# Causal attention, linear cross-attention, then two local-attention layers with gated MLP

A Trainium2 kernel in raw Bass, and a series of changes to it. Each change is traced through the code, then its result is given.

The kernel runs five instruction streams that meet only through semaphores. The tensor engine fills eight PSUM banks, and the scalar and vector engines evacuate them. Every fill of a bank has a running number n: `wait_free` asks that read[bank] has reached n before the fill, `wait_full` asks for full[bank] at n + 1 before the evacuation, and `wait_read` asks for read[bank] at n + 1. Fixed formulas (`use_s`, `use_t`, `use_z`, `use_q`, `use_v`, `use_k`) number the 32 attention units, and `take` numbers later uses onward from `count`. SP issues the loads and stores, and GPSIMD does the reciprocal square roots, the probability scaling and the adds of b2.

## The inputs

The reference program's inputs, by name, type and shape:

~~~text
x: float32 [4, 512, 256]
ctx_1024: float32 [4, 512, 256]
mask_BxS2_bk1: bool [4, 512]
L0_attn_W_Q: float32 [16, 64, 256]
L0_attn_W_K: float32 [16, 64, 256]
L0_attn_W_V: float32 [16, 64, 256]
L0_attn_W_O: float32 [16, 256, 64]
L0_xattn_Wq: float32 [256, 256]
L0_xattn_bq: float32 [256]
L0_xattn_Wk: float32 [256, 256]
L0_xattn_bk: float32 [256]
L0_xattn_Wv: float32 [256, 256]
L0_xattn_bv: float32 [256]
L0_xattn_Wo: float32 [256, 256]
L0_xattn_bo: float32 [256]
L0_ffn_wqkv: float32 [2, 256, 1536]
L0_ffn_q_scale: float32 [2, 64]
L0_ffn_k_scale: float32 [2, 64]
L0_ffn_wo: float32 [2, 512, 256]
L0_ffn_ln_g: float32 [2, 256]
L0_ffn_ln_b: float32 [2, 256]
L0_ffn_w1: float32 [2, 256, 1364]
L0_ffn_b1: float32 [2, 1364]
L0_ffn_w2: float32 [2, 682, 256]
L0_ffn_b2: float32 [2, 256]
~~~

## The kernel

This version passes the check below. Parts that the changes do not touch are left out, as marked.

~~~python
from contextlib import ExitStack
import numpy as np
import concourse.bass as bass
from concourse import mybir
F32 = mybir.dt.float32
U8 = mybir.dt.uint8
ALU = mybir.AluOpType
ACT = mybir.ActivationFunctionType
AX = mybir.AxisListType
P = 128
B, S, D = 4, 512, 256
T = S // P
E2 = D // P
AH, ADH = 16, 64
PAIRS = AH // 2
XH, XDH = 16, 16
DEPTH, FH, FDH = 2, 8, 64
INNER = FH * FDH
FPAIRS = FH // 2
HID = int(D * 4 * 2 / 3)
NF = 6
FT = -(-HID // NF)
FL = HID - FT * (NF - 1)
W = 128
QK_SCALE = 8.0
NEG = -1e30
LN_EPS = 1e-5
NORM_EPS = 1e-12
TRI = [P * (i + 1) for i in range(T)]
TRI_AT = [sum(TRI[:i]) for i in range(T + 1)]
KEYB = [S - P * j for j in range(T)]
KEYB_AT = [0, 512, 1024, 896]
T_TILES = ((0,), (1, 3), (2,))
LOC = 2 * P
LOC_N = P + LOC * (T - 1)
GELU_T = 2
def loc_at(w):
    return 0 if w == 0 else P + LOC * (w - 1)
# ... lines 39 to 61 left out
def build(nc, a, out, x2_dram):
    with ExitStack() as ctx:
        def sem(name):
            return ctx.enter_context(nc.semaphore(name))
        def sbt(stack, name, shape, dt=F32):
            return stack.enter_context(nc.sbuf_tensor(name, shape, dt))
        psum = [ctx.enter_context(nc.psum_tensor(f"psum{i}", [P, 512], F32)) for i in range(8)]
# ... lines 69 to 148 left out
        lneg = sbt(ctx, "lneg", [P, 2, 2, T])
        lden = sbt(ctx, "lden", [P, 2, 2, T])
        lrden = sbt(ctx, "lrden", [P, 2, 2, T])
        loT = sbt(ctx, "loT", [P, FPAIRS, S])
        hs = sbt(ctx, "hs", [P, T, P])
        hn = sbt(ctx, "hn", [P, T, D])
        hnT = sbt(ctx, "hnT", [P, E2, S])
        gl = sbt(ctx, "gl", [FT, GELU_T, S])
        hid = sbt(ctx, "hid", [FT, NF, S])
        ld_const, ld_xw, ld_wo = sem("ld_const"), sem("ld_xw"), sem("ld_wo")
        ld_ctx = [sem(f"ld_ctx{b}") for b in range(B)]
        ld_x = [sem(f"ld_x{b}") for b in range(B)]
        ld_qk, ld_v = sem("ld_qk"), sem("ld_v")
        set0 = sem("set0")
        ln_stats, ln_mv = sem("ln_stats"), sem("ln_mv")
        ln_eps, ln_rstd = sem("ln_eps"), sem("ln_rstd")
        ln_done = sem("ln_done")
        s_neg, s_rden = sem("s_neg"), sem("s_rden")
        s_exp, s_prob = sem("s_exp"), sem("s_prob")
        k_keep, k_min, k_fin, k_ss, k_rec, k_done = (
# ... lines 169 to 175 left out
            sem(n) for n in ("ld_rot", "ld_small", "ld_wqkv", "ld_lwo", "ld_w1", "ld_w2"))
        set1 = sem("set1")
        l_tab, l_ss, l_ssm, l_neg, l_rden = (
            sem(n) for n in ("l_tab", "l_ss", "l_ssm", "l_neg", "l_rden"))
        l_sq, l_exp = sem("l_sq"), sem("l_exp")
        l_q, l_kadd, l_rn, l_k, l_prob = (sem(n) for n in ("l_q", "l_kadd", "l_rn", "l_k", "l_prob"))
        hs_ld = sem("hs_ld")
        f_stats, f_mv, f_hn = sem("f_stats"), sem("f_mv"), sem("f_hn")
        f_eps, f_rstd, f_b2 = sem("f_eps"), sem("f_rstd"), sem("f_b2")
        x2_ld = [sem(f"x2_ld{b}") for b in range(B)]
        fin_done, out_st = sem("fin_done"), sem("out_st")
        passed_v, passed_p = sem("passed_v"), sem("passed_p")
        NU = PAIRS * B
        def use_s(u, h, k):
            return k, 2 * u + h
        def use_t(u, h, k):
            n = 3 * h + k
            return 3 + n % 2, 3 * u + (B + n // 2)
        def use_z(u):
            return 5, u
        def use_q(u):
            return 6, 2 * u
        def use_v(u):
            return 6, 2 * u + 1
        def use_k(u):
            return 7, u
        count = [2 * NU] * 3 + [B + 3 * NU] * 2 + [NU, 2 * NU, NU]
        plan = {}
        def take(key, bank):
            plan[key] = (bank, count[bank])
            count[bank] += 1
        for b in range(B):
            for tp in range(2):
                take(("wo", b, tp), (2 * b + tp) % 3)
        for b in range(B):
            for t in range(T):
# ... lines 212 to 228 left out
        NLU = B * FPAIRS
# ... lines 230 to 232 left out
        def turn(key, which):
            take(key, banks[which][turns[which] % len(banks[which])])
            turns[which] += 1
        def plan_q(b, t):
            if t == 0:
                turn(("hT", b, 0), "t")
                turn(("hT", b, 1), "t")
            for what in "vqk":
                turn((what, b, t), "g")
        def plan_tqk(b, t):
            turn(("Tq", b, t), "t")
            turn(("Tk", b, t), "t")
        def plan_s(u):
            for h in range(2):
                take(("S", u, h, 0), 0)
                take(("S", u, h, 1), 1)
# ... lines 249 to 286 left out
        def lay(key, l):
            bank, n = plan[key]
            return bank, l * per_layer[bank] + (base[bank] + n)
        def wait_free(pe, use):
            bank, n = use
            if not (isinstance(n, int) and n == 0):
                pe.wait_ge(read[bank], n)
            return psum[bank]
        def wait_full(eng, use):
            bank, n = use
            eng.wait_ge(full[bank], n + 1)
            return psum[bank]
        def wait_read(eng, use):
            bank, n = use
            eng.wait_ge(read[bank], n + 1)
        def pass_wait(eng, passed):
            eng.sem_inc(passed, 1)
        def frows(f):
            return FT if f < NF - 1 else FL
        def x2_back(b):
            flat = lqz[:, b // 2, 2 * (b % 2):2 * (b % 2) + 2, :, :].rearrange("p a h s -> p (a h s)")
            return flat[:, 0:T * D].rearrange("p (t e) -> p t e", e=D)
        block = ctx.enter_context(nc.Block())
        @block.sync
        def _(sp):
            for name, t in (("c_ident", ident), ("c_causal", causal), ("c_local", local)):
                sp.dma_start(t[:, :], a[name]).then_inc(ld_const, 16)
            for b in range(B):
                sp.dma_start(x[:, b, :, :], a["x"][b].rearrange("(t p) e -> p t e", p=P)).then_inc(ld_x[b], 16)
            sp.dma_start(wst[:, 0:2], a["w_pairs"][0, :, 0:2]).then_inc(ld_qk, 16)
            sp.dma_start(wst[:, 2], a["w_pairs"][0, :, 2]).then_inc(ld_v, 16)
            sp.dma_start(woT[:, :, :], a["attn_wo"].rearrange("(k p) e -> p k e", p=P)).then_inc(ld_wo, 16)
            for t, src in ((xwq, "xwq"), (xwkv, "xwkv"), (xwo, "xwo")):
                sp.dma_start(t[:, :, :], a[src].rearrange("(k p) e -> p k e", p=P)).then_inc(ld_xw, 16)
            sp.dma_start(xbkv[:, :], a["xbkv"].partition_broadcast(P)).then_inc(ld_xw, 16)
            sp.dma_start(xbo[:, :], a["xbo"].partition_broadcast(P)).then_inc(ld_xw, 16)
            sp.dma_start(xbq[:, :], a["xbq"]).then_inc(ld_xw, 16)
            sp.dma_start(xmask[:, :, :], a["mask"]).then_inc(ld_xw, 16)
            sp.dma_start(heads[:, :], a["c_heads"]).then_inc(ld_xw, 16)
            def layer_qkv_weights(l):
                sp.dma_start(wqkv[:, :, :], a["wqkv"][l].rearrange("(k p) c -> p k c", p=P)).then_inc(ld_wqkv, 16)
            def layer_mlp_weights(l):
                sp.dma_start(wo[:, :, :], a["wo"][l].rearrange("(k p) c -> p k c", p=P)).then_inc(ld_lwo, 16)
                sp.dma_start(w1[:, :, :], a["w1"][l].rearrange("(k p) c -> p k c", p=P)).then_inc(ld_w1, 16)
            def layer_w2(l):
                main = a["w2"][l, 0:FT * (NF - 1), :].rearrange("(k p) c -> p k c", p=FT)
                sp.dma_start(w2[:, 0:NF - 1, :], main).then_inc(ld_w2, 16)
                sp.dma_start(w2[0:FL, NF - 1, :], a["w2"][l, FT * (NF - 1):HID, :]).then_inc(ld_w2, 16)
            def layer_small(l):
                sp.dma_start(qk_scale[:, 0, :], a["q_scale"][l].partition_broadcast(P)).then_inc(ld_small, 16)
                sp.dma_start(qk_scale[:, 1, :], a["k_scale"][l].partition_broadcast(P)).then_inc(ld_small, 16)
                sp.dma_start(lng[:, :], a["ln_g"][l]).then_inc(ld_small, 16)
                sp.dma_start(lnb[:, :], a["ln_b"][l]).then_inc(ld_small, 16)
                sp.dma_start(b1[:, :, :], a["b1"][l]).then_inc(ld_small, 16)
                sp.dma_start(b2[:, :], a["b2"][l].partition_broadcast(P)).then_inc(ld_small, 16)
            layer_qkv_weights(0)
            layer_mlp_weights(0)
            with sp.Fori(1, PAIRS) as p:
                wait_full(sp, use_k(p * B - 1))
                sp.dma_start(wst[:, 0:2], a["w_pairs"][p, :, 0:2]).then_inc(ld_qk, 16)
                wait_full(sp, use_v(p * B - 1))
                sp.dma_start(wst[:, 2], a["w_pairs"][p, :, 2]).then_inc(ld_v, 16)
            wait_full(sp, use_z(NU - 1))
            for b in range(B):
                sp.dma_start(ctxT[:, :, b, :], a["ctxT"][b].rearrange("(k p) s -> p k s", p=P)).then_inc(ld_ctx[b], 16)
            for b in range(B):
                wait_read(sp, plan["xw", b, 0])
                wait_read(sp, plan["xw", b, 1])
                sp.dma_start(x2_dram[b].rearrange("(t p) e -> p t e", p=P), x[:, b, :, :]).then_inc(x2_st, 16)
            sp.wait_ge(ln_done, 3 * B)
            sp.wait_ge(x2_st, 16 * B)
            sp.dma_start(rot[:, :, :, :], a["c_rot"]).then_inc(ld_rot, 16)
            layer_small(0)
            layer_w2(0)
# ... lines 361 to 372 left out
                        wait_full(sp, lay(("w2", B - 1, 0), l))
                        wait_full(sp, lay(("w2", B - 1, 1), l))
                        layer_mlp_weights(l + 1)
                        layer_w2(l + 1)
                        sp.wait_ge(f_b2, (l + 1) * B)
                        layer_small(l + 1)
            for h in range(2):
                wait_full(sp, lay(("S", NLU - 1, 1, h), DEPTH - 1))
            for b in range(B):
                sp.dma_start(x2_back(b), x2_dram[b].rearrange("(t p) e -> p t e", p=P)).then_inc(x2_ld[b], 16)
            for b in range(B):
                sp.wait_ge(fin_done, b + 1)
                sp.dma_start(out[b].rearrange("(t p) e -> p t e", p=P), y[:, b, :, :]).then_inc(out_st, 16)
            sp.wait_ge(out_st, 16 * B)
        @block.gpsimd
        def _(pool):
            pool.memset(neg_half[:, :], -0.5).then_inc(set0, 1)
            pool.memset(qz[:, :, :], 0.0).then_inc(set0, 1)
            pool.wait_ge(set0, 1)
            def norm_rstd(n):
                pool.wait_ge(ln_mv, T * (n + 1))
                pool.tensor_scalar(rstd[:, n % 2, :], mv[:, n % 2, :, 1], LN_EPS, None, ALU.add).then_inc(ln_eps, 1)
                pool.wait_ge(ln_eps, n + 1)
                pool.tensor_tensor(rstd[:, n % 2, :], rstd[:, n % 2, :], neg_half[:, 0:T], ALU.pow)\
                    .then_inc(ln_rstd, 1)
            for b in range(B):
                norm_rstd(b)
            def probabilities(u, j):
                for h in range(2):
                    pool.wait_ge(s_rden, 2 * u + (h + 1))
                    for i in range(T):
                        pr = probs[:, j % 2, h, TRI_AT[i]:TRI_AT[i + 1]]
                        ins = pool.tensor_tensor(pr, pr, rden[:, j % 2, h, i:i + 1].broadcast_to([P, TRI[i]]),
                                                 ALU.mult)
                    ins.then_inc(s_prob, 1)
            with pool.Fori(0, PAIRS) as p:
                for j in range(B):
                    probabilities(p * B + j, j)
            pool.wait_ge(ld_xw, 16 * 8)
            for b in range(B):
                norm_rstd(B + b)
# ... lines 414 to 429 left out
            def local_probabilities(u, l):
                for h in range(2):
                    pool.wait_ge(l_rden, l * (2 * NLU) + (2 * u + h + 1))
                    pr = lp[:, u % 2, h, 0:P]
                    pool.tensor_tensor(pr, pr, lrden[:, u % 2, h, 0:1].broadcast_to([P, P]), ALU.mult)
                    pr = lp[:, u % 2, h, P:LOC_N].rearrange("p (w c) -> p w c", c=LOC)
                    r = lrden[:, u % 2, h, 1:T].rearrange("p (w o) -> p w o", o=1).broadcast_to([P, T - 1, LOC])
                    pool.tensor_tensor(pr, pr, r, ALU.mult).then_inc(l_prob, 1)
# ... lines 438 to 452 left out
            def mlp_rstd(b, l):
                n = b + 1
                pool.wait_ge(f_mv, l * (T * B) + T * n)
                pass_wait(pool, passed_p)
                pool.tensor_scalar(rstd[:, 0, :], mv[:, 0, :, 1], LN_EPS, None, ALU.add).then_inc(f_eps, 1)
                pool.wait_ge(f_eps, l * B + n)
                pool.tensor_tensor(rstd[:, 0, :], rstd[:, 0, :], neg_half[:, 0:T], ALU.pow).then_inc(f_rstd, 1)
            def mlp_bias(b, l):
                pool.wait_ge(f_hn, l * B + (b + 1))
                for t in range(T):
                    ins = pool.tensor_tensor(y[:, b, t, :], y[:, b, t, :], b2[:, :], ALU.add)
                ins.then_inc(f_b2, 1)
# ... lines 465 to 476 left out
                            mlp_bias(b - 1, l)
                mlp_rstd(B - 1, l)
                mlp_bias(B - 1, l)
        @block.scalar
        def _(act):
            def copy(dst, src):
                return act.activation(dst, src, ACT.Copy)
            for b in range(B):
                for e in range(E2):
                    bank = wait_full(act, (3 + e, b))
                    copy(xnT[:, e, b, :], bank[:, :]).then_inc(read[3 + e], 1)
            def evac_q(u):
                bank = wait_full(act, use_q(u))
                copy(qz[0:ADH, 0, :], bank[0:ADH, :])
                copy(qz[ADH:P, 1, :], bank[ADH:P, :]).then_inc(read[6], 1)
            def evac_v(u, j):
                bank = wait_full(act, use_v(u))
                copy(v[:, j % 2, :, :], bank[:, :].rearrange("p (t c) -> p t c", c=P)).then_inc(read[6], 1)
            def exponentials(u, j):
                for h in range(2):
# ... lines 497 to 502 left out
            def evac_pT(u, n):
                h, k = divmod(n, 3)
                bank = wait_full(act, use_t(u, h, k))
                at = KEYB_AT[T_TILES[k][0]]
                w = sum(KEYB[j] for j in T_TILES[k])
                copy(pT[:, h, at:at + w], bank[:, 0:w]).then_inc(read[use_t(u, h, k)[0]], 1)
            def slot(u, j, ahead):
                if ahead >= 1:
# ... lines 511 to 555 left out
            def evac_hT(b, l):
                use = lay(("hT", b, 0), l)
                bank = wait_full(act, use)
                copy(hT[:, 0, 0:S], bank[:, :]).then_inc(read[use[0]], 1)
# ... lines 560 to 568 left out
            def evac_tq(b, t, l):
                use = lay(("Tq", b, t), l)
                src = wait_full(act, use)[:, :].rearrange("p (j s) -> p j s", s=P)
                cols = slice(t * P, (t + 1) * P)
                copy(lqz[0:FDH, b % 2, :, 0, cols], src[0:FDH])
                copy(lqz[FDH:P, b % 2, :, 1, cols], src[FDH:P]).then_inc(read[use[0]], 1)
# ... lines 575 to 601 left out
            with act.Fori(0, DEPTH) as l:
# ... lines 603 to 610 left out
                for b in range(B):
                    for j in range(FPAIRS):
# ... lines 613 to 619 left out
                        for h in range(2):
                            use = lay(("T", u, h, 0), l)
                            bank = wait_full(act, use)
                            copy(lpT[:, h, 0:S], bank[:, :]).then_inc(read[use[0]], 1)
                        if b + 1 < B:
                            evac_tq(b + 1, j, l)
                        use = lay(("O", u), l)
                        bank = wait_full(act, use)
                        copy(loT[:, j, :], bank[:, :]).then_inc(read[use[0]], 1)
                        if u + 1 < NLU:
                            local_exponentials(u + 1, l)
# ... lines 631 to 633 left out
        def _(dve):
            def norm_stats(n, src):
                for t in range(T):
                    dve.bn_stats(stats[:, n % 2, t, 0:6], src[:, t, :]).then_inc(ln_stats, 1)
                dve.wait_ge(ln_stats, T * (n + 1))
                for t in range(T):
                    dve.bn_aggr(mv[:, n % 2, t, :], stats[:, n % 2, t, 0:6]).then_inc(ln_mv, 1)
            def norm_apply(n, src, dst):
                dve.wait_ge(ln_mv, T * (n + 1))
                dve.wait_ge(ln_rstd, n + 1)
                for t in range(T):
                    ins = dve.tensor_scalar(dst[:, t, :], src[:, t, :], mv[:, n % 2, t, 0:1], rstd[:, n % 2, t:t + 1],
                                            ALU.subtract, ALU.mult)
                ins.then_inc(ln_done, 1)
            dve.wait_ge(ld_const, 16 * 3)
            for b in range(B + 1):
                if b < B:
                    dve.wait_ge(ld_x[b], 16)
                    norm_stats(b, x[:, b])
                if b >= 1:
                    if b >= 3:
                        wait_full(dve, (3, b - 3))
                        wait_full(dve, (4, b - 3))
                    norm_apply(b - 1, x[:, b - 1], xn[:, (b - 1) % 2])
            def evac_k(u):
                bank = wait_full(dve, use_k(u))
                dve.tensor_copy(kT[:, :], bank[:, :]).then_inc(read[7], 1)
            def masked_scores(u, j):
                for h in range(2):
                    for k, blocks in enumerate(((3,), (2, 0), (1,))):
                        bank = wait_full(dve, use_s(u, h, k))
                        pass_wait(dve, passed_v)
                        at = 0
                        for i in blocks:
# ... lines 668 to 676 left out
            def inverse_sums(u, j):
                for h in range(2):
                    dve.wait_ge(s_exp, 2 * u + (h + 1))
                    dve.reciprocal(rden[:, j % 2, h, :], den[:, j % 2, h, :]).then_inc(s_rden, 1)
            def evac_pT(u, n):
                h, k = divmod(n, 3)
                bank = wait_full(dve, use_t(u, h, k))
                at = KEYB_AT[T_TILES[k][0]]
                w = sum(KEYB[j] for j in T_TILES[k])
                dve.tensor_copy(pT[:, h, at:at + w], bank[:, 0:w]).then_inc(read[use_t(u, h, k)[0]], 1)
            def slot(u, j, ahead, z):
                if ahead >= 1:
# ... lines 689 to 708 left out
            def add_attention(b):
                for tp in range(2):
                    use = plan["wo", b, tp]
                    bank = wait_full(dve, use)
                    xs = x[:, b, 2 * tp:2 * tp + 2, :]
                    dve.tensor_tensor(xs, bank[:, :].rearrange("p (t e) -> p t e", e=D), xs, ALU.add)\
                        .then_inc(read[use[0]], 1)
            def norm2_stats(b):
                wait_read(dve, plan["wo", b, 0])
                wait_read(dve, plan["wo", b, 1])
                norm_stats(B + b, x[:, b])
            def norm2_apply(b):
                if b >= 2:
                    wait_full(dve, plan["x1T", b - 2, 0])
                    wait_full(dve, plan["x1T", b - 2, 1])
                norm_apply(B + b, x[:, b], xn[:, b % 2])
            def add_kv_bias(b):
                for t in range(T):
                    use = plan["kv", b, t]
                    bank = wait_full(dve, use)
                    dve.tensor_tensor(kv[:, b % 2, t, :], bank[:, :], xbkv[:, :], ALU.add).then_inc(read[use[0]], 1)
# ... lines 730 to 754 left out
            def mask_kv(b):
                use = plan["KV", b]
                bank = wait_full(dve, use)
                for e in range(E2):
                    ins = dve.tensor_tensor(kvm[:, b, e, :], bank[:, e * P:(e + 1) * P], heads[:, :], ALU.mult)
                ins.then_inc(read[use[0]], 1)
# ... lines 761 to 818 left out
            def tables():
                H = FDH // 2
# ... lines 821 to 828 left out
            def evac_hT(b, l):
                use = lay(("hT", b, 1), l)
                bank = wait_full(dve, use)
                dve.tensor_copy(hT[:, 1, 1:S + 1], bank[:, :]).then_inc(read[use[0]], 1)
# ... lines 833 to 855 left out
            def evac_tk(b, t, l):
                use = lay(("Tk", b, t), l)
                bank = wait_full(dve, use)
                dve.tensor_copy(lkT[:, b % 2, :, t * P:(t + 1) * P], bank[:, :].rearrange("p (j s) -> p j s", s=P))\
                    .then_inc(read[use[0]], 1)
            def local_scores(u, l):
                b, j = divmod(u, FPAIRS)
                if j == 0:
                    dve.wait_ge(l_rn, l * (B * T) + (T * b + T))
                for h in range(2):
                    for k in range(2):
                        use = lay(("S", u, h, k), l)
                        bank = wait_full(dve, use)
                        pass_wait(dve, passed_v)
                        at = 0
                        for w in (2 * k, 2 * k + 1):
                            lo, hi = loc_at(w), loc_at(w + 1)
                            ins = dve.tensor_tensor_reduce(
                                lp[:, u % 2, h, lo:hi], bank[:, at:at + hi - lo], local[:, LOC - (hi - lo):LOC], 1.0,
                                -3e38, ALU.add, ALU.max, lmax[:, u % 2, h, w:w + 1])
                            at += hi - lo
                        ins.then_inc(read[use[0]], 1)
                    for k in range(2):
# ... lines 879 to 881 left out
            def local_inverse_sums(u, l):
                for h in range(2):
                    dve.wait_ge(l_exp, l * (2 * NLU) + (2 * u + h + 1))
                    dve.reciprocal(lrden[:, u % 2, h, :], lden[:, u % 2, h, :]).then_inc(l_rden, 1)
            def add_to_y(what, b, l):
                for tp in range(2):
                    use = lay((what, b, tp), l)
                    bank = wait_full(dve, use)
                    ys = y[:, b, 2 * tp:2 * tp + 2, :]
                    dve.tensor_tensor(ys, bank[:, :].rearrange("p (t e) -> p t e", e=D), ys, ALU.add)\
                        .then_inc(read[use[0]], 1)
            def mlp_norm(b, l):
                for tp in range(2):
                    wait_read(dve, lay(("lwo", b, tp), l))
                for t in range(T):
                    dve.bn_stats(stats[:, 0, t, 0:6], y[:, b, t, 0:P]).then_inc(f_stats, 1)
                dve.wait_ge(hs_ld, l * (32 * B) + 32 * (b + 1))
                for t in range(T):
                    dve.bn_stats(stats[:, 0, t, 6:12], hs[:, t, :]).then_inc(f_stats, 1)
                dve.wait_ge(f_stats, l * (2 * T * B) + 2 * T * (b + 1))
                pass_wait(dve, passed_v)
                for t in range(T):
                    dve.bn_aggr(mv[:, 0, t, :], stats[:, 0, t, :]).then_inc(f_mv, 1)
                dve.wait_ge(f_mv, l * (T * B) + T * (b + 1))
                dve.wait_ge(f_rstd, l * B + (b + 1))
                for t in range(T):
                    dve.tensor_scalar(hn[:, t, 0:P], y[:, b, t, 0:P], mv[:, 0, t, 0:1], rstd[:, 0, t:t + 1],
                                      ALU.subtract, ALU.mult)
                    ins = dve.tensor_scalar(hn[:, t, P:D], hs[:, t, :], mv[:, 0, t, 0:1], rstd[:, 0, t:t + 1],
                                            ALU.subtract, ALU.mult)
# ... lines 912 to 959 left out
                        if u + 1 < NLU:
                            local_scores(u + 1, l)
                for j in range(FPAIRS):
                    if j == 1:
                        mlp_norm(B - 1, l)
                    mlp(B - 1, j, l)
            for b in range(B):
                for tp in range(2):
                    wait_read(dve, lay(("w2", b, tp), DEPTH - 1))
                dve.wait_ge(x2_ld[b], 16)
                dve.tensor_tensor(y[:, b, :, :], y[:, b, :, :], x2_back(b), ALU.add).then_inc(fin_done, 1)
        @block.tensor
        def _(pe):
            mm = pe.matmul
            def product(dst, pairs, last=None, **kw):
                for i, (lhsT, rhs) in enumerate(pairs):
                    ins = mm(dst, lhsT, rhs, start=i == 0, stop=i == len(pairs) - 1, **kw)
                return ins
            pe.wait_ge(ld_const, 16 * 3)
            for b in range(B):
                pe.wait_ge(ln_done, b + 1)
                for e in range(E2):
                    bank = wait_free(pe, (3 + e, b))
                    for t in range(T):
                        ins = pe.transpose(bank[:, t * P:(t + 1) * P], xn[:, b % 2, t, e * P:(e + 1) * P], ident[:, :])
                    ins.then_inc(full[3 + e], 1)
            def project_qk(u, b, p):
                pe.wait_ge(ld_qk, 16 * (p + 1))
                for i, use in enumerate((use_q(u), use_k(u))):
                    bank = wait_free(pe, use)
                    product(bank[:, :], [(wst[:, i, e, :], xnT[:, e, b, :]) for e in range(E2)])\
                        .then_inc(full[use[0]], 1)
            def project_v(u, b, p):
                pe.wait_ge(ld_v, 16 * (p + 1))
                use = use_v(u)
                bank = wait_free(pe, use)
                for t in range(T):
                    ins = product(bank[:, t * P:(t + 1) * P],
                                  [(xnT[:, e, b, t * P:(t + 1) * P], wst[:, 2, e, :]) for e in range(E2)])
                ins.then_inc(full[use[0]], 1)
            def scores(u):
                wait_read(pe, use_q(u))
                wait_read(pe, use_k(u))
                for h in range(2):
                    for k, blocks in enumerate(((3,), (2, 0), (1,))):
                        bank = wait_free(pe, use_s(u, h, k))
                        at = 0
                        for i in blocks:
                            ins = mm(bank[:, at:at + TRI[i]], kT[:, i * P:(i + 1) * P], qz[:, h, 0:TRI[i]],
                                     start=True, stop=True)
                            at += TRI[i]
                        ins.then_inc(full[k], 1)
            def transposes(u, j):
                for h in range(2):
                    pe.wait_ge(s_prob, 2 * u + (h + 1))
                    for k, blocks in enumerate(T_TILES):
                        use = use_t(u, h, k)
                        bank = wait_free(pe, use)
                        at = 0
                        for c in blocks:
                            for i in range(c, T):
                                lo = TRI_AT[i] + c * P
                                ins = pe.transpose(bank[:, at:at + P], probs[:, j % 2, h, lo:lo + P], ident[:, :])
                                at += P
                        ins.then_inc(full[use[0]], 1)
            def weighted_values(u, j):
                for k in (1, 2):
                    wait_read(pe, use_t(u, 1, k))
                wait_read(pe, use_v(u))
                bank = wait_free(pe, use_z(u))
                for c in range(T):
                    for h in range(2):
                        rows = slice(h * ADH, (h + 1) * ADH)
                        ins = mm(bank[rows, c * P:S], v[:, j % 2, c, rows],
                                 pT[:, h, KEYB_AT[c]:KEYB_AT[c] + KEYB[c]], start=c == 0, stop=c == T - 1)
                ins.then_inc(full[5], 1)
            def slot(u, j, p, ahead):
                if ahead >= 1:
                    scores(u + 1)
                if ahead >= 2:
                    project_qk(u + 2, (j + 2) % B, p + (j + 2) // B)
                transposes(u, j)
                weighted_values(u, j)
                if ahead >= 2:
                    project_v(u + 2, (j + 2) % B, p + (j + 2) // B)
            for e in range(E2):
                wait_read(pe, (3 + e, B - 1))
            project_qk(0, 0, 0)
            project_v(0, 0, 0)
            scores(0)
            project_qk(1, 1, 0)
            project_v(1, 1, 0)
            with pe.Fori(0, PAIRS - 1) as p:
                for j in range(B):
                    slot(p * B + j, j, p, 2)
            for j in range(B):
                slot(NU - B + j, j, PAIRS - 1, B - 1 - j)
            pe.wait_ge(ld_wo, 16)
            for b in range(B):
                wait_read(pe, use_z(NU - B + b))
                for tp in range(2):
                    use = plan["wo", b, tp]
                    bank = wait_free(pe, use)
                    for i in range(2):
                        t = 2 * tp + i
                        ins = product(bank[:, i * D:(i + 1) * D],
                                      [(zT[:, k, b, t * P:(t + 1) * P], woT[:, k, :]) for k in range(PAIRS)])
                    ins.then_inc(full[use[0]], 1)
            def keys_values(b):
                for t in range(T):
                    use = plan["kv", b, t]
                    bank = wait_free(pe, use)
                    product(bank[:, :], [(ctxT[:, e, b, t * P:(t + 1) * P], xwkv[:, e, :]) for e in range(E2)])\
                        .then_inc(full[use[0]], 1)
            def norm2_T(b):
                pe.wait_ge(ln_done, B + b + 1)
                for e in range(E2):
                    use = plan["x1T", b, e]
                    bank = wait_free(pe, use)
                    for t in range(T):
                        ins = pe.transpose(bank[:, t * P:(t + 1) * P], xn[:, b % 2, t, e * P:(e + 1) * P], ident[:, :])
                    ins.then_inc(full[use[0]], 1)
            def k_t_v(b):
                pe.wait_ge(k_done, b + 1)
                use = plan["KV", b]
                bank = wait_free(pe, use)
                for e in range(E2):
                    ins = product(bank[:, e * P:(e + 1) * P],
                                  [(kf[:, b % 2, t, e * P:(e + 1) * P], kv[:, b % 2, t, D + e * P:D + (e + 1) * P])
                                   for t in range(T)])
                ins.then_inc(full[use[0]], 1)
            pe.wait_ge(ld_xw, 16 * 8)
            for b in range(B):
                pe.wait_ge(ld_ctx[b], 16)
                keys_values(b)
                norm2_T(b)
                if b:
                    k_t_v(b - 1)
            k_t_v(B - 1)
            for s in range(B + 2):
                if s < B:
                    for e in range(E2):
                        wait_read(pe, plan["x1T", s, e])
                    for c in range(E2):
                        use = plan["xq", s, c]
                        bank = wait_free(pe, use)
                        product(bank[:, :], [(xwq[:, e, c * P:(c + 1) * P], xnT[:, e, s, :]) for e in range(E2)])\
                            .then_inc(full[use[0]], 1)
                if 1 <= s <= B:
                    b = s - 1
                    pe.wait_ge(kvs_done, 2 * (b + 1))
                    for e in range(E2):
                        use = plan["xo", b, e]
                        bank = wait_free(pe, use)
                        product(bank[:, :], [(kvs[:, b % 2, e, :], qT[:, b % 2, e, :])]).then_inc(full[use[0]], 1)
                if s >= 2:
                    b = s - 2
                    for e in range(E2):
                        wait_read(pe, plan["xo", b, e])
                    for tp in range(2):
                        use = plan["xw", b, tp]
                        bank = wait_free(pe, use)
                        for i in range(2):
                            t = 2 * tp + i
                            ins = product(bank[:, i * D:(i + 1) * D],
                                          [(oxT[:, b % 2, e, t * P:(t + 1) * P], xwo[:, e, :]) for e in range(E2)])
                        ins.then_inc(full[use[0]], 1)
            def transposed_y(b, l):
                for tp in range(2):
                    wait_read(pe, lay(("w2", b, tp), l - 1))
                for e in range(E2):
                    use = lay(("hT", b, e), l)
                    bank = wait_free(pe, use)
                    for t in range(T):
                        ins = pe.transpose(bank[:, t * P:(t + 1) * P], y[:, b, t, e * P:(e + 1) * P], ident[:, :])
                    ins.then_inc(full[use[0]], 1)
            def qkv_tile(b, t, l):
                if t == 0:
# ... lines 1138 to 1140 left out
                for what, c in (("v", 2), ("q", 0), ("k", 1)):
                    use = lay((what, b, t), l)
                    bank = wait_free(pe, use)
                    product(bank[:, :], [(hT[:, e, t * P:(t + 1) * P], wqkv[:, e, c * INNER:(c + 1) * INNER])
                                         for e in range(E2)]).then_inc(full[use[0]], 1)
            def transposed_qk(b, t, l):
                for i, (what, done) in enumerate((("Tq", l_q), ("Tk", l_k))):
                    pe.wait_ge(done, l * (B * T) + (T * b + t + 1))
                    use = lay((what, b, t), l)
                    bank = wait_free(pe, use)
                    for j in range(FPAIRS):
                        ins = pe.transpose(bank[:, j * P:(j + 1) * P], ra[:, i, j * P:(j + 1) * P], ident[:, :])
                    ins.then_inc(full[use[0]], 1)
            def local_scores(u, l):
                b, j = divmod(u, FPAIRS)
# ... lines 1156 to 1158 left out
                for h in range(2):
                    for k in range(2):
# ... lines 1161 to 1163 left out
                        for w in (2 * k, 2 * k + 1):
# ... lines 1165 to 1168 left out
                            at += n
                        ins.then_inc(full[use[0]], 1)
            def local_transposes(u, l):
                for h in range(2):
                    pe.wait_ge(l_prob, l * (2 * NLU) + (2 * u + h + 1))
                    for k in range(2):
                        use = lay(("T", u, h, k), l)
                        bank = wait_free(pe, use)
                        at = 0
                        for c in (2 * k, 2 * k + 1):
                            for w in range(c, min(c + 2, T)):
                                lo = loc_at(w) + (P if w == c and w else 0)
                                ins = pe.transpose(bank[:, at:at + P], lp[:, u % 2, h, lo:lo + P], ident[:, :])
                                at += P
                        ins.then_inc(full[use[0]], 1)
            def local_values(u, l):
                b, j = divmod(u, FPAIRS)
                for k in range(2):
                    wait_read(pe, lay(("T", u, 1, k), l))
                if j == 0:
                    wait_read(pe, lay(("v", b, T - 1), l))
                use = lay(("O", u), l)
                bank = wait_free(pe, use)
                for c in range(T):
                    n = LOC if c < T - 1 else P
                    for h in range(2):
                        rows = slice(h * FDH, (h + 1) * FDH)
                        cols = slice((2 * j + h) * FDH, (2 * j + h + 1) * FDH)
                        ins = mm(bank[rows, c * P:c * P + n], lv[:, b % 2, c, cols],
                                 lpT[:, h, c * LOC:c * LOC + n], start=c == 0, stop=c == T - 1, skip_group_check=True)
                ins.then_inc(full[use[0]], 1)
            def mlp(b, j, l):
                if j == 0:
# ... lines 1202 to 1204 left out
                    for tp in range(2):
                        use = lay(("lwo", b, tp), l)
                        bank = wait_free(pe, use)
                        for i in range(2):
                            t = 2 * tp + i
                            ins = product(bank[:, i * D:(i + 1) * D],
                                          [(loT[:, k, t * P:(t + 1) * P], wo[:, k, :]) for k in range(FPAIRS)])
                        ins.then_inc(full[use[0]], 1)
                if j == 1:
                    pe.wait_ge(f_hn, l * B + (b + 1))
                    for e in range(E2):
                        use = lay(("hnT", b, e), l)
                        bank = wait_free(pe, use)
                        for t in range(T):
                            ins = pe.transpose(bank[:, t * P:(t + 1) * P], hn[:, t, e * P:(e + 1) * P], ident[:, :])
                        ins.then_inc(full[use[0]], 1)
                    for e in range(E2):
                        wait_read(pe, lay(("hnT", b, e), l))
                    if b == 0:
                        pe.wait_ge(ld_w1, l * 16 + 16)
                if j in (1, 2):
                    for f in range(3 * (j - 1), 3 * j):
                        m = frows(f)
                        for what, lo in (("w1g", HID + f * FT), ("w1a", f * FT)):
                            use = lay((what, b, f), l)
                            bank = wait_free(pe, use)
                            product(bank[0:m, :], [(w1[:, e, lo:lo + m], hnT[:, e, :]) for e in range(E2)])\
                                .then_inc(full[use[0]], 1)
                if j == 3:
                    for f in range(NF - 3, NF):
                        wait_read(pe, lay(("w1a", b, f), l))
                    if b == 0:
                        pe.wait_ge(ld_w2, l * 32 + 32)
                    for tp in range(2):
                        use = lay(("w2", b, tp), l)
                        bank = wait_free(pe, use)
                        for i in range(2):
                            t = 2 * tp + i
                            ins = product(bank[:, i * D:(i + 1) * D],
                                          [(hid[0:frows(f), f, t * P:(t + 1) * P], w2[0:frows(f), f, :])
                                           for f in range(NF)])
                        ins.then_inc(full[use[0]], 1)
            pe.wait_ge(ln_done, 3 * B)
            with pe.Fori(0, DEPTH) as l:
# ... lines 1249 to 1270 left out
def kernel(x, ctx_1024, mask_BxS2_bk1, L0_attn_W_Q, L0_attn_W_K, L0_attn_W_V, L0_attn_W_O, L0_xattn_Wq, L0_xattn_bq,
# ... lines 1272 to 1275 left out
    def by_pairs(w):
        return np.asarray(w).reshape(PAIRS, P, E2, P).transpose(0, 3, 2, 1)
    def by_rows(w):
        return np.asarray(w).reshape(*np.shape(w)[:-1], E2, P).swapaxes(-1, -2)
    def hidden_rows(w):
        parts = np.asarray(w).reshape(DEPTH, 2, HID)
        filled = np.concatenate([parts, np.zeros((DEPTH, 2, FT * NF - HID), parts.dtype)], 2)
        return filled.reshape(DEPTH, 2, NF, FT).transpose(0, 3, 1, 2)
    arrays = {
        "x": x,
        "ctxT": np.asarray(ctx_1024).transpose(0, 2, 1),
        "mask": np.asarray(mask_BxS2_bk1).reshape(B, T, P).transpose(2, 0, 1),
        "w_pairs": np.stack([by_pairs(L0_attn_W_Q), by_pairs(L0_attn_W_K), by_pairs(L0_attn_W_V)], 2),
        "attn_wo": np.asarray(L0_attn_W_O).transpose(0, 2, 1).reshape(AH * ADH, D),
        "xwq": np.asarray(L0_xattn_Wq).T, "xbq": by_rows(L0_xattn_bq),
        "xwkv": np.concatenate([np.asarray(L0_xattn_Wk).T, np.asarray(L0_xattn_Wv).T], 1),
        "xbkv": np.concatenate([np.asarray(L0_xattn_bk), np.asarray(L0_xattn_bv)]),
        "xwo": np.asarray(L0_xattn_Wo).T, "xbo": L0_xattn_bo,
        "wqkv": L0_ffn_wqkv, "q_scale": L0_ffn_q_scale, "k_scale": L0_ffn_k_scale, "wo": L0_ffn_wo,
        "ln_g": by_rows(L0_ffn_ln_g), "ln_b": by_rows(L0_ffn_ln_b), "w1": L0_ffn_w1, "b1": hidden_rows(L0_ffn_b1), "w2": L0_ffn_w2, "b2": L0_ffn_b2,
    }
# ... lines 1297 to 1299 left out
    for name, value in arrays.items():
        value = np.ascontiguousarray(value)
        feeds[f"in_{name}"] = value
        aps[name] = nc.dram_tensor(f"in_{name}", value.shape, mybir.dt.from_np(value.dtype), kind="ExternalInput").ap()
    out = nc.dram_tensor("out", (B, S, D), F32, kind="ExternalOutput").ap()
    x2_dram = nc.dram_tensor("x2_scratch", (B, S, D), F32).ap()
# ... lines 1306 to 1309 left out
~~~

## The check

Each version is built for the chip and then run in the instruction-level simulator with its race detector on. The run must end, and the outputs must be finite and agree with the reference within bounds. A version can fail by a data race (a PSUM bank conflict among them), a semaphore race, a deadlock, NaN or inf, wrong values, a read of memory that it has not written, or a refusal by the build. The simulator fills memory that was never written with NaN and refuses most reads of bytes that still belong to an earlier tile.

## Change 1, to the kernel above

This one passes the check and is taken as given; a later change starts from it.

~~~diff
--- before.py
+++ after.py
@@ -866,7 +866,6 @@
                     for k in range(2):
                         use = lay(("S", u, h, k), l)
                         bank = wait_full(dve, use)
-                        pass_wait(dve, passed_v)
                         at = 0
                         for w in (2 * k, 2 * k + 1):
                             lo, hi = loc_at(w), loc_at(w + 1)
@@ -899,7 +898,6 @@
                 for t in range(T):
                     dve.bn_stats(stats[:, 0, t, 6:12], hs[:, t, :]).then_inc(f_stats, 1)
                 dve.wait_ge(f_stats, l * (2 * T * B) + 2 * T * (b + 1))
-                pass_wait(dve, passed_v)
                 for t in range(T):
                     dve.bn_aggr(mv[:, 0, t, :], stats[:, 0, t, :]).then_inc(f_mv, 1)
                 dve.wait_ge(f_mv, l * (T * B) + T * (b + 1))
@@ -1284,7 +1282,7 @@
     arrays = {
         "x": x,
         "ctxT": np.asarray(ctx_1024).transpose(0, 2, 1),
-        "mask": np.asarray(mask_BxS2_bk1).reshape(B, T, P).transpose(2, 0, 1),
+        "mask": np.asarray(mask_BxS2_bk1).view(np.uint8).reshape(B, T, P).transpose(2, 0, 1),
         "w_pairs": np.stack([by_pairs(L0_attn_W_Q), by_pairs(L0_attn_W_K), by_pairs(L0_attn_W_V)], 2),
         "attn_wo": np.asarray(L0_attn_W_O).transpose(0, 2, 1).reshape(AH * ADH, D),
         "xwq": np.asarray(L0_xattn_Wq).T, "xbq": by_rows(L0_xattn_bq),
~~~

## Change 2, to the kernel above

~~~diff
--- before.py
+++ after.py
@@ -188,18 +188,20 @@
         NU = PAIRS * B
         def use_s(u, h, k):
             return k, 2 * u + h
+        def use_x(b, e):
+            return (3, b) if e == 0 else (4 + b % 2, b // 2)
         def use_t(u, h, k):
             n = 3 * h + k
-            return 3 + n % 2, 3 * u + (B + n // 2)
+            return 3 + n % 2, 3 * u + n // 2 + (B // 2 if n % 2 else B)
         def use_z(u):
-            return 5, u
+            return 5, u + B // 2
         def use_q(u):
             return 6, 2 * u
         def use_v(u):
             return 6, 2 * u + 1
         def use_k(u):
             return 7, u
-        count = [2 * NU] * 3 + [B + 3 * NU] * 2 + [NU, 2 * NU, NU]
+        count = [2 * NU] * 3 + [B + 3 * NU, B // 2 + 3 * NU, B // 2 + NU, 2 * NU, NU]
         plan = {}
         def take(key, bank):
             plan[key] = (bank, count[bank])
@@ -483,8 +485,8 @@
                 return act.activation(dst, src, ACT.Copy)
             for b in range(B):
                 for e in range(E2):
-                    bank = wait_full(act, (3 + e, b))
-                    copy(xnT[:, e, b, :], bank[:, :]).then_inc(read[3 + e], 1)
+                    bank = wait_full(act, use_x(b, e))
+                    copy(xnT[:, e, b, :], bank[:, :]).then_inc(read[use_x(b, e)[0]], 1)
             def evac_q(u):
                 bank = wait_full(act, use_q(u))
                 copy(qz[0:ADH, 0, :], bank[0:ADH, :])
@@ -652,8 +654,8 @@
                     norm_stats(b, x[:, b])
                 if b >= 1:
                     if b >= 3:
-                        wait_full(dve, (3, b - 3))
-                        wait_full(dve, (4, b - 3))
+                        wait_full(dve, use_x(b - 3, 0))
+                        wait_full(dve, use_x(b - 3, 1))
                     norm_apply(b - 1, x[:, b - 1], xn[:, (b - 1) % 2])
             def evac_k(u):
                 bank = wait_full(dve, use_k(u))
@@ -979,10 +981,10 @@
             for b in range(B):
                 pe.wait_ge(ln_done, b + 1)
                 for e in range(E2):
-                    bank = wait_free(pe, (3 + e, b))
+                    bank = wait_free(pe, use_x(b, e))
                     for t in range(T):
                         ins = pe.transpose(bank[:, t * P:(t + 1) * P], xn[:, b % 2, t, e * P:(e + 1) * P], ident[:, :])
-                    ins.then_inc(full[3 + e], 1)
+                    ins.then_inc(full[use_x(b, e)[0]], 1)
             def project_qk(u, b, p):
                 pe.wait_ge(ld_qk, 16 * (p + 1))
                 for i, use in enumerate((use_q(u), use_k(u))):
~~~

The change adds use_x, which alternates the second xnT transpose between banks 4 and 5, and shifts use_t, use_z and count to suit. Two things are to be checked: whether the offsets in use_t, use_z and count equal the uses made earlier on each bank, and whether every wait_read before project_qk(0, 0, 0) names a count that its bank reaches by then.

`use_x(b, 0)` puts four tiles on bank 3; `use_x(b, 1)` puts b = 0, 2 on bank 4 and b = 1, 3 on bank 5, two each. `use_t` starts at B = 4 for even n on bank 3 and at B // 2 = 2 for odd n on bank 4, and `use_z` starts at 2. With 96 tiles on each of banks 3 and 4 and 32 on bank 5, the totals are 100, 98 and 34, which are the numbers in `count`. The offsets agree.

The loop before `project_qk(0, 0, 0)` still runs `wait_read(pe, (3 + e, B - 1))`. It asks for read[3] >= 4, which four copies supply, then for read[4] >= 4. Bank 4 has had two fills and two copies, so read[4] is 2. The third read belongs to use_t(0, 0, 1), whose transposes stand behind this wait. They need probabilities from `scores(0)`, which needs `evac_q(0)` and `evac_k(0)`. Those wait for full[6] >= 1 and full[7] >= 1, and `project_qk(0, 0, 0)`, behind the same wait, is the first to raise them. The circle is closed, and the kernel deadlocks.

Verdict: it deadlocks.

Result: the version deadlocked.

~~~text
DeadlockException: Deadlock detected!
simulate(): machine quiescent with 22 timeline(s) still parked — deadlock:
  core 0 I-2197: parked on SemWait { wait: SyncWait { sync_type: semaphore, id: 107, ant_name: Some("full7"), wait_mode: sem_ge_imm, wait_value: Some(1), wait_reg: None }, receive_overhead_ns: 7 }
  core 0 I-2199: parked on DeviceAcquire { device: Engine { engine: DVE, component: WAIT_STAGE }, role: OTHER, parts: DeviceParts { mask: 65535, mode: 0 } }
  core 0 I-231: parked on SemWait { wait: SyncWait { sync_type: semaphore, id: 136, ant_name: Some("s_rden"), wait_mode: sem_ge_reg, wait_value: None, wait_reg: Some("Pool_tmp_228") }, receive_overhead_ns: 35 }
  core 0 I-232: parked on DeviceAcquire { device: Engine { engine: Pool, component: WAIT_STAGE }, role: OTHER, parts: DeviceParts { mask: 65535, mode: 0 } }
[cut]
~~~

## Change 3, to the kernel above

~~~diff
--- before.py
+++ after.py
@@ -155,8 +155,7 @@
         hnT = sbt(ctx, "hnT", [P, E2, S])
         gl = sbt(ctx, "gl", [FT, GELU_T, S])
         hid = sbt(ctx, "hid", [FT, NF, S])
-        ld_const, ld_xw, ld_wo = sem("ld_const"), sem("ld_xw"), sem("ld_wo")
-        ld_ctx = [sem(f"ld_ctx{b}") for b in range(B)]
+        ld_const, ld_xw, ld_wo, ld_ctx = sem("ld_const"), sem("ld_xw"), sem("ld_wo"), sem("ld_ctx")
         ld_x = [sem(f"ld_x{b}") for b in range(B)]
         ld_qk, ld_v = sem("ld_qk"), sem("ld_v")
         set0 = sem("set0")
@@ -182,8 +181,7 @@
         hs_ld = sem("hs_ld")
         f_stats, f_mv, f_hn = sem("f_stats"), sem("f_mv"), sem("f_hn")
         f_eps, f_rstd, f_b2 = sem("f_eps"), sem("f_rstd"), sem("f_b2")
-        x2_ld = [sem(f"x2_ld{b}") for b in range(B)]
-        fin_done, out_st = sem("fin_done"), sem("out_st")
+        x2_ld, fin_done, out_st = sem("x2_ld"), sem("fin_done"), sem("out_st")
         passed_v, passed_p = sem("passed_v"), sem("passed_p")
         NU = PAIRS * B
         def use_s(u, h, k):
@@ -348,7 +346,7 @@
                 sp.dma_start(wst[:, 2], a["w_pairs"][p, :, 2]).then_inc(ld_v, 16)
             wait_full(sp, use_z(NU - 1))
             for b in range(B):
-                sp.dma_start(ctxT[:, :, b, :], a["ctxT"][b].rearrange("(k p) s -> p k s", p=P)).then_inc(ld_ctx[b], 16)
+                sp.dma_start(ctxT[:, :, b, :], a["ctxT"][b].rearrange("(k p) s -> p k s", p=P)).then_inc(ld_ctx, 16)
             for b in range(B):
                 wait_read(sp, plan["xw", b, 0])
                 wait_read(sp, plan["xw", b, 1])
@@ -379,7 +377,7 @@
             for h in range(2):
                 wait_full(sp, lay(("S", NLU - 1, 1, h), DEPTH - 1))
             for b in range(B):
-                sp.dma_start(x2_back(b), x2_dram[b].rearrange("(t p) e -> p t e", p=P)).then_inc(x2_ld[b], 16)
+                sp.dma_start(x2_back(b), x2_dram[b].rearrange("(t p) e -> p t e", p=P)).then_inc(x2_ld, 16)
             for b in range(B):
                 sp.wait_ge(fin_done, b + 1)
                 sp.dma_start(out[b].rearrange("(t p) e -> p t e", p=P), y[:, b, :, :]).then_inc(out_st, 16)
@@ -966,7 +964,7 @@
             for b in range(B):
                 for tp in range(2):
                     wait_read(dve, lay(("w2", b, tp), DEPTH - 1))
-                dve.wait_ge(x2_ld[b], 16)
+                dve.wait_ge(x2_ld, 16 * (b + 1))
                 dve.tensor_tensor(y[:, b, :, :], y[:, b, :, :], x2_back(b), ALU.add).then_inc(fin_done, 1)
         @block.tensor
         def _(pe):
@@ -1023,8 +1021,9 @@
                                 at += P
                         ins.then_inc(full[use[0]], 1)
             def weighted_values(u, j):
-                for k in (1, 2):
-                    wait_read(pe, use_t(u, 1, k))
+                for h in range(2):
+                    for k in range(3):
+                        wait_read(pe, use_t(u, h, k))
                 wait_read(pe, use_v(u))
                 bank = wait_free(pe, use_z(u))
                 for c in range(T):
@@ -1090,7 +1089,7 @@
                 ins.then_inc(full[use[0]], 1)
             pe.wait_ge(ld_xw, 16 * 8)
             for b in range(B):
-                pe.wait_ge(ld_ctx[b], 16)
+                pe.wait_ge(ld_ctx, 16 * (b + 1))
                 keys_values(b)
                 norm2_T(b)
                 if b:
@@ -1183,8 +1182,9 @@
                         ins.then_inc(full[use[0]], 1)
             def local_values(u, l):
                 b, j = divmod(u, FPAIRS)
-                for k in range(2):
-                    wait_read(pe, lay(("T", u, 1, k), l))
+                for h in range(2):
+                    for k in range(2):
+                        wait_read(pe, lay(("T", u, h, k), l))
                 if j == 0:
                     wait_read(pe, lay(("v", b, T - 1), l))
                 use = lay(("O", u), l)
@@ -1231,7 +1231,7 @@
                             product(bank[0:m, :], [(w1[:, e, lo:lo + m], hnT[:, e, :]) for e in range(E2)])\
                                 .then_inc(full[use[0]], 1)
                 if j == 3:
-                    for f in range(NF - 3, NF):
+                    for f in range(NF):
                         wait_read(pe, lay(("w1a", b, f), l))
                     if b == 0:
                         pe.wait_ge(ld_w2, l * 32 + 32)
@@ -1284,7 +1284,7 @@
     arrays = {
         "x": x,
         "ctxT": np.asarray(ctx_1024).transpose(0, 2, 1),
-        "mask": np.asarray(mask_BxS2_bk1).reshape(B, T, P).transpose(2, 0, 1),
+        "mask": np.asarray(mask_BxS2_bk1).view(np.uint8).reshape(B, T, P).transpose(2, 0, 1),
         "w_pairs": np.stack([by_pairs(L0_attn_W_Q), by_pairs(L0_attn_W_K), by_pairs(L0_attn_W_V)], 2),
         "attn_wo": np.asarray(L0_attn_W_O).transpose(0, 2, 1).reshape(AH * ADH, D),
         "xwq": np.asarray(L0_xattn_Wq).T, "xbq": by_rows(L0_xattn_bq),
~~~

The change merges the per-batch ld_ctx and x2_ld semaphores into one each, widens three groups of wait_read on the tensor engine, and views the mask as uint8. Two things are to be checked: whether ld_ctx or x2_ld at 16 * (b + 1) proves that batch b's own transfer has landed, and whether every added wait_read names an evacuation that completes without later tensor-engine work.

SP issues four loads of `ctxT[:, :, b, :]` with no wait between them, each with `.then_inc(ld_ctx, 16)`. The tensor engine's wait is 16 for batch 0, and `keys_values(0)` then reads that batch. The Trainium skill's page "DMA: Bandwidth & Descriptors" states that the 16 arrive as single increments from engines that finish independently, and that a second transfer in flight on the semaphore can fill the first one's count. With 128 partitions, 16 engines take part: fifteen increments of batch 0 and one of batch 1 make 16 while one engine's share of batch 0 is missing. The wait does not identify its transfer, which is a semaphore race and a real hazard on the chip. x2_ld has the same fault, but its loads follow the last layer's scores, so ld_ctx is met first.

In `weighted_values`, the kept waits are 3u + 7 on read[3] and read[4], and the added ones are 3u + 6 or less. The added T and w1a tiles are filled before those of the kept waits. The added waits close no circle; the race on ld_ctx decides.

Verdict: it fails with a semaphore race.

Result: the version failed with a semaphore race.

~~~text
SemaphoreRace: PE (I-5411) waits for semaphore $119 ld_ctx >= 16, which can be met by SP (I-101) (incremented it to 16) and also by SP (I-104) (incremented it to 64): on hardware the wait may pass after either.
~~~

## Change 4, to the kernel above

~~~diff
--- before.py
+++ after.py
@@ -188,18 +188,20 @@
         NU = PAIRS * B
         def use_s(u, h, k):
             return k, 2 * u + h
+        def use_x(b, e):
+            return (3, b) if e == 0 else (4 + b % 2, b // 2)
         def use_t(u, h, k):
             n = 3 * h + k
-            return 3 + n % 2, 3 * u + (B + n // 2)
+            return 3 + n % 2, 3 * u + n // 2 + (B // 2 if n % 2 else B)
         def use_z(u):
-            return 5, u
+            return 5, u + B // 2
         def use_q(u):
             return 6, 2 * u
         def use_v(u):
             return 6, 2 * u + 1
         def use_k(u):
             return 7, u
-        count = [2 * NU] * 3 + [B + 3 * NU] * 2 + [NU, 2 * NU, NU]
+        count = [2 * NU] * 3 + [B + 3 * NU, B // 2 + 3 * NU, B // 2 + NU, 2 * NU, NU]
         plan = {}
         def take(key, bank):
             plan[key] = (bank, count[bank])
@@ -483,8 +485,8 @@
                 return act.activation(dst, src, ACT.Copy)
             for b in range(B):
                 for e in range(E2):
-                    bank = wait_full(act, (3 + e, b))
-                    copy(xnT[:, e, b, :], bank[:, :]).then_inc(read[3 + e], 1)
+                    bank = wait_full(act, use_x(b, e))
+                    copy(xnT[:, e, b, :], bank[:, :]).then_inc(read[use_x(b, e)[0]], 1)
             def evac_q(u):
                 bank = wait_full(act, use_q(u))
                 copy(qz[0:ADH, 0, :], bank[0:ADH, :])
@@ -652,8 +654,8 @@
                     norm_stats(b, x[:, b])
                 if b >= 1:
                     if b >= 3:
-                        wait_full(dve, (3, b - 3))
-                        wait_full(dve, (4, b - 3))
+                        wait_full(dve, use_x(b - 3, 0))
+                        wait_full(dve, use_x(b - 3, 1))
                     norm_apply(b - 1, x[:, b - 1], xn[:, (b - 1) % 2])
             def evac_k(u):
                 bank = wait_full(dve, use_k(u))
@@ -979,10 +981,10 @@
             for b in range(B):
                 pe.wait_ge(ln_done, b + 1)
                 for e in range(E2):
-                    bank = wait_free(pe, (3 + e, b))
+                    bank = wait_free(pe, use_x(b, e))
                     for t in range(T):
                         ins = pe.transpose(bank[:, t * P:(t + 1) * P], xn[:, b % 2, t, e * P:(e + 1) * P], ident[:, :])
-                    ins.then_inc(full[3 + e], 1)
+                    ins.then_inc(full[use_x(b, e)[0]], 1)
             def project_qk(u, b, p):
                 pe.wait_ge(ld_qk, 16 * (p + 1))
                 for i, use in enumerate((use_q(u), use_k(u))):
@@ -1042,8 +1044,9 @@
                 weighted_values(u, j)
                 if ahead >= 2:
                     project_v(u + 2, (j + 2) % B, p + (j + 2) // B)
-            for e in range(E2):
-                wait_read(pe, (3 + e, B - 1))
+            wait_read(pe, use_x(B - 1, 0))
+            wait_read(pe, use_x(B - 2, 1))
+            wait_read(pe, use_x(B - 1, 1))
             project_qk(0, 0, 0)
             project_v(0, 0, 0)
             scores(0)
~~~

The change routes the xnT transposes through use_x over banks 3, 4 and 5, shifts use_t, use_z and count, and rewrites the waits before project_qk(0, 0, 0). Two things are to be checked: whether the three wait_read calls cover every copy into xnT with counts already due, and whether the offsets in use_t, use_z and count match the earlier uses of each bank.

The copies into xnT number eight, one per `use_x(b, e)`. Bank 3 takes four, bank 4 takes b = 0 and 2, and bank 5 takes b = 1 and 3. `use_x(B - 1, 0)` is (3, 3), so its wait is read[3] >= 4; `use_x(B - 2, 1)` is (4, 1), read[4] >= 2; `use_x(B - 1, 1)` is (5, 1), read[5] >= 2. 4 + 2 + 2 = 8, so the waits cover every copy. All eight fills precede them on the tensor queue, and the scalar copies need only `wait_full`, so the counts are due.

`use_t` gives bank 3 an offset of B = 4 and bank 4 an offset of B // 2 = 2, the numbers of xnT tiles made there. `use_z` gives bank 5 an offset of 2, so the first `wait_free(pe, use_z(0))` asks for read[5] >= 2, after both xnT tiles have been copied out. Each unit adds three tiles to banks 3 and 4 and one to bank 5: 4 + 96 = 100, 2 + 96 = 98 and 2 + 32 = 34, exactly what `count` holds. Planned uses continue without a gap or an overlap.

Verdict: it passes the check.

Result: the version passed the check.

## Change 5, to the kernel above

~~~diff
--- before.py
+++ after.py
@@ -1183,8 +1183,9 @@
                         ins.then_inc(full[use[0]], 1)
             def local_values(u, l):
                 b, j = divmod(u, FPAIRS)
-                for k in range(2):
-                    wait_read(pe, lay(("T", u, 1, k), l))
+                for h in range(2):
+                    for k in range(2):
+                        wait_read(pe, lay(("T", u, h, k), l))
                 if j == 0:
                     wait_read(pe, lay(("v", b, T - 1), l))
                 use = lay(("O", u), l)
@@ -1231,7 +1232,7 @@
                             product(bank[0:m, :], [(w1[:, e, lo:lo + m], hnT[:, e, :]) for e in range(E2)])\
                                 .then_inc(full[use[0]], 1)
                 if j == 3:
-                    for f in range(NF - 3, NF):
+                    for f in range(NF):
                         wait_read(pe, lay(("w1a", b, f), l))
                     if b == 0:
                         pe.wait_ge(ld_w2, l * 32 + 32)
@@ -1284,7 +1285,7 @@
     arrays = {
         "x": x,
         "ctxT": np.asarray(ctx_1024).transpose(0, 2, 1),
-        "mask": np.asarray(mask_BxS2_bk1).reshape(B, T, P).transpose(2, 0, 1),
+        "mask": np.asarray(mask_BxS2_bk1).view(np.uint8).reshape(B, T, P).transpose(2, 0, 1),
         "w_pairs": np.stack([by_pairs(L0_attn_W_Q), by_pairs(L0_attn_W_K), by_pairs(L0_attn_W_V)], 2),
         "attn_wo": np.asarray(L0_attn_W_O).transpose(0, 2, 1).reshape(AH * ADH, D),
         "xwq": np.asarray(L0_xattn_Wq).T, "xbq": by_rows(L0_xattn_bq),
~~~

The change makes local_values wait for both heads' transposes, makes mlp wait for every w1a block, and passes the mask as a uint8 view. Two things are to be checked: whether every added wait_read names a read count reached without tensor-engine work that comes after it, and whether the viewed mask keeps the element count, values and dtype that xmask expects.

`local_transposes` fills both tiles of head 0 before those of head 1. For k = 0 the scalar loop copies h = 0 and then h = 1 behind `wait_full` alone, so head 0's read count is the earlier. For both k, the matmuls in `local_values` already read `lpT[:, h, c * LOC:c * LOC + n]` of both heads in the given kernel, which passes the race detector; head 0's copies are thus finished ahead of those matmuls without later tensor work. In `mlp`, w1a blocks 0 to 2 are filled at j == 1 and 3 to 5 at j == 2. The products at j == 3 already read `hid[0:frows(f), f, t * P:(t + 1) * P]` for all six f, so evacuations 0 to 2 precede them in the same way. Each added wait names a count already due.

The mask's 4 x 512 elements fill `reshape(B, T, P)`, 4 * 4 * 128 = 2048. The file declares `U8` beside `F32`, and SP's load does not cast, so the mask is byte-wide. Its uint8 view keeps 2048 elements, every stored byte, and the type of xmask.

Verdict: it passes the check.

Result: the version passed the check.

## Change 6, on top of change 1

~~~diff
--- before.py
+++ after.py
@@ -155,8 +155,7 @@
         hnT = sbt(ctx, "hnT", [P, E2, S])
         gl = sbt(ctx, "gl", [FT, GELU_T, S])
         hid = sbt(ctx, "hid", [FT, NF, S])
-        ld_const, ld_xw, ld_wo = sem("ld_const"), sem("ld_xw"), sem("ld_wo")
-        ld_ctx = [sem(f"ld_ctx{b}") for b in range(B)]
+        ld_const, ld_xw, ld_wo, ld_ctx = sem("ld_const"), sem("ld_xw"), sem("ld_wo"), sem("ld_ctx")
         ld_x = [sem(f"ld_x{b}") for b in range(B)]
         ld_qk, ld_v = sem("ld_qk"), sem("ld_v")
         set0 = sem("set0")
@@ -182,8 +181,7 @@
         hs_ld = sem("hs_ld")
         f_stats, f_mv, f_hn = sem("f_stats"), sem("f_mv"), sem("f_hn")
         f_eps, f_rstd, f_b2 = sem("f_eps"), sem("f_rstd"), sem("f_b2")
-        x2_ld = [sem(f"x2_ld{b}") for b in range(B)]
-        fin_done, out_st = sem("fin_done"), sem("out_st")
+        x2_ld, fin_done, out_st = sem("x2_ld"), sem("fin_done"), sem("out_st")
         passed_v, passed_p = sem("passed_v"), sem("passed_p")
         NU = PAIRS * B
         def use_s(u, h, k):
@@ -348,7 +346,7 @@
                 sp.dma_start(wst[:, 2], a["w_pairs"][p, :, 2]).then_inc(ld_v, 16)
             wait_full(sp, use_z(NU - 1))
             for b in range(B):
-                sp.dma_start(ctxT[:, :, b, :], a["ctxT"][b].rearrange("(k p) s -> p k s", p=P)).then_inc(ld_ctx[b], 16)
+                sp.dma_start(ctxT[:, :, b, :], a["ctxT"][b].rearrange("(k p) s -> p k s", p=P)).then_inc(ld_ctx, 16)
             for b in range(B):
                 wait_read(sp, plan["xw", b, 0])
                 wait_read(sp, plan["xw", b, 1])
@@ -379,7 +377,7 @@
             for h in range(2):
                 wait_full(sp, lay(("S", NLU - 1, 1, h), DEPTH - 1))
             for b in range(B):
-                sp.dma_start(x2_back(b), x2_dram[b].rearrange("(t p) e -> p t e", p=P)).then_inc(x2_ld[b], 16)
+                sp.dma_start(x2_back(b), x2_dram[b].rearrange("(t p) e -> p t e", p=P)).then_inc(x2_ld, 16)
             for b in range(B):
                 sp.wait_ge(fin_done, b + 1)
                 sp.dma_start(out[b].rearrange("(t p) e -> p t e", p=P), y[:, b, :, :]).then_inc(out_st, 16)
@@ -866,6 +864,7 @@
                     for k in range(2):
                         use = lay(("S", u, h, k), l)
                         bank = wait_full(dve, use)
+                        pass_wait(dve, passed_v)
                         at = 0
                         for w in (2 * k, 2 * k + 1):
                             lo, hi = loc_at(w), loc_at(w + 1)
@@ -898,6 +897,7 @@
                 for t in range(T):
                     dve.bn_stats(stats[:, 0, t, 6:12], hs[:, t, :]).then_inc(f_stats, 1)
                 dve.wait_ge(f_stats, l * (2 * T * B) + 2 * T * (b + 1))
+                pass_wait(dve, passed_v)
                 for t in range(T):
                     dve.bn_aggr(mv[:, 0, t, :], stats[:, 0, t, :]).then_inc(f_mv, 1)
                 dve.wait_ge(f_mv, l * (T * B) + T * (b + 1))
@@ -964,7 +964,7 @@
             for b in range(B):
                 for tp in range(2):
                     wait_read(dve, lay(("w2", b, tp), DEPTH - 1))
-                dve.wait_ge(x2_ld[b], 16)
+                dve.wait_ge(x2_ld, 16 * (b + 1))
                 dve.tensor_tensor(y[:, b, :, :], y[:, b, :, :], x2_back(b), ALU.add).then_inc(fin_done, 1)
         @block.tensor
         def _(pe):
@@ -1088,7 +1088,7 @@
                 ins.then_inc(full[use[0]], 1)
             pe.wait_ge(ld_xw, 16 * 8)
             for b in range(B):
-                pe.wait_ge(ld_ctx[b], 16)
+                pe.wait_ge(ld_ctx, 16 * (b + 1))
                 keys_values(b)
                 norm2_T(b)
                 if b:
~~~

The change replaces the per-batch ld_ctx and x2_ld semaphores by one cumulative semaphore each and restores the passed_v increments in local_scores and mlp_norm. Two things are to be checked: whether x2_ld at 16 * (b + 1) proves that the data of x2_back(b) has landed, and whether ld_ctx at 16 * (b + 1) proves that batch b of ctxT has landed before keys_values(b).

SP issues the four loads into `x2_back(b)` back to back, each with `.then_inc(x2_ld, 16)`, and the vector engine waits for `16 * (b + 1)`. Only 64, at b = 3, needs every increment; 16, 32 and 48 can be made up partly of a later batch's increments. This is a fault, but SP reaches these loads only after `wait_full(sp, lay(("S", NLU - 1, 1, h), DEPTH - 1))`, in the last layer.

The loads of ctxT come long before that, also four in a row with no wait between them, now all on ld_ctx. Each spans 128 partitions, so 16 engines add 1 apiece. The Trainium skill's page "DMA: Bandwidth & Descriptors" says that these engines finish independently and that two transfers in flight on one semaphore can fill each other's count. Fifteen increments from batch 0 and one from batch 1 satisfy `pe.wait_ge(ld_ctx, 16 * (b + 1))` at b = 0, and `keys_values(0)` then reads a partition group that has not landed. The restored `sem_inc` calls add no order here. The first wait on ld_ctx is a semaphore race, harmful on the chip too.

Verdict: it fails with a semaphore race.

Result: the version failed with a semaphore race.

~~~text
SemaphoreRace: PE (I-5379) waits for semaphore $119 ld_ctx >= 16, which can be met by SP (I-101) (incremented it to 16) and also by SP (I-104) (incremented it to 64): on hardware the wait may pass after either.
~~~

## Change 7, on top of change 4

~~~diff
--- before.py
+++ after.py
@@ -654,8 +654,8 @@
                     norm_stats(b, x[:, b])
                 if b >= 1:
                     if b >= 3:
-                        wait_full(dve, use_x(b - 3, 0))
-                        wait_full(dve, use_x(b - 3, 1))
+                        wait_full(dve, (3, b - 3))
+                        wait_full(dve, (4, b - 3))
                     norm_apply(b - 1, x[:, b - 1], xn[:, (b - 1) % 2])
             def evac_k(u):
                 bank = wait_full(dve, use_k(u))
~~~

The change makes the vector engine's waits before norm_apply name banks 3 and 4 at index b - 3 instead of the uses given by use_x. Two things are to be checked: whether those counts on full[3] and full[4] prove that both transposes of batch b - 3 have read xn before it is overwritten, and whether full[4] reaches its count without that norm_apply.

`norm_apply(b - 1, x[:, b - 1], xn[:, (b - 1) % 2])` overwrites the slot of batch b - 3. At b = 3 the waits are full[3] >= 1 and full[4] >= 1, and batch 0's transposes are uses (3, 0) and (4, 0), an exact match. At b = 4 they are full[3] >= 2 and full[4] >= 2. Batch 1's transposes are (3, 1) and (5, 0), so full[4] names another tile: its second fill is (4, 1), the second transpose of batch 2. The tensor loop issues (5, 0) before (4, 1). The Trainium skill's page "TensorE: Matmul & The Clock Gate" states that matmuls complete in program order, and a transpose is a matmul, so full[4] at 2 proves that batch 1's slot has been read.

Fill (4, 1) needs `pe.wait_ge(ln_done, b + 1)` with b = 2, three increments, the last from norm_apply(2), which the vector engine ran at b = 3. Its `wait_free` asks for read[4] >= 1, the copy of batch 0, and the fill before it, (3, 2), asks for read[3] >= 2, a copy of batch 1. None of these needs norm_apply(3), so the count arrives.

Verdict: it passes the check.

Result: the version passed the check.
